# A change to a kernel

A Trainium2 kernel in raw Bass. Each change is traced through the code before it is run; then its result is given, and at the end why.

## The inputs

From the reference program:

~~~python
kernel_name = 'mk_adaln_d1_jaxref_r4_31f03b'
_drawn_inputs = setup_inputs
def setup_inputs(seed: int=0):
    np.random.seed(seed)
    _w = jnp.asarray
    def _L0_attn_setup():
        import jax, jax.numpy as jnp
        import numpy as np
        B, S, D = (8, 2048, 256)
        MIN_RAD, MAX_RAD = (0.9, 0.999)
        def _a_param_init(key, d):
            unif = jax.random.uniform(key, (d,))
            a = 0.5 * jnp.log(unif * (MAX_RAD ** 2 - MIN_RAD ** 2) + MIN_RAD ** 2)
            return jnp.log(jnp.exp(-a) - 1.0)
        key = jax.random.key(seed)
        ks = jax.random.split(key, 6)
        s = 1.0 / np.sqrt(D)
        return {'x': jax.random.normal(ks[0], (B, S, D), jnp.float32), 'W_in': jax.random.normal(ks[1], (D, D), jnp.float32) * s, 'b_in': jnp.zeros((D,), jnp.float32), 'W_gx': jax.random.normal(ks[2], (D, D), jnp.float32) * s, 'b_gx': jnp.zeros((D,), jnp.float32), 'W_ga': jax.random.normal(ks[3], (D, D), jnp.float32) * s, 'b_ga': jnp.zeros((D,), jnp.float32), 'a_param': _a_param_init(ks[4], D), 'W_out': jax.random.normal(ks[5], (D, D), jnp.float32) * s, 'b_out': jnp.zeros((D,), jnp.float32)}
    _L0_attn_in = _L0_attn_setup()
    def _L0_ffn_setup():
        import jax, jax.numpy as jnp
        import numpy as np
        N, T, D = (4, 1024, 256)
        NUM_EXPERTS = 8
        EXPERT_CAP = 2.0
        MLP_RATIO = 4
        HIDDEN = MLP_RATIO * D
        key = jax.random.key(seed)
        k1, k2, k3, k4 = jax.random.split(key, 4)
        x = jax.random.normal(k1, (N, T, D), dtype=jnp.float32)
        gate_w = jax.random.truncated_normal(k2, -2.0, 2.0, (D, NUM_EXPERTS), dtype=jnp.float32) * 0.02
        w1 = jax.random.normal(k3, (NUM_EXPERTS, D, HIDDEN), dtype=jnp.float32) * 0.02
        w2 = jax.random.normal(k4, (NUM_EXPERTS, HIDDEN, D), dtype=jnp.float32) * 0.02
        return {'x': x, 'gate_w': gate_w, 'w1': w1, 'w2': w2}
    _L0_ffn_in = _L0_ffn_setup()
    _L0_c = _w((lambda *s: np.random.randn(*s).astype(np.float32) * 0.05)(4, 256))
    _L0_wmod = _w((lambda *s: np.random.randn(*s).astype(np.float32) * 0.05)(256, 6 * 256) * 256 ** (-0.5))
    _d = {'L0_attn_x': _L0_attn_in['x'], 'L0_attn_W_in': _L0_attn_in['W_in'], 'L0_attn_b_in': _L0_attn_in['b_in'], 'L0_attn_W_gx': _L0_attn_in['W_gx'], 'L0_attn_b_gx': _L0_attn_in['b_gx'], 'L0_attn_W_ga': _L0_attn_in['W_ga'], 'L0_attn_b_ga': _L0_attn_in['b_ga'], 'L0_attn_a_param': _L0_attn_in['a_param'], 'L0_attn_W_out': _L0_attn_in['W_out'], 'L0_attn_b_out': _L0_attn_in['b_out'], 'L0_ffn_gate_w': _L0_ffn_in['gate_w'], 'L0_ffn_w1': _L0_ffn_in['w1'], 'L0_ffn_w2': _L0_ffn_in['w2'], 'L0_c': _L0_c, 'L0_wmod': _L0_wmod}
    _x0 = _d['L0_attn_x']
    _d['L0_attn_x'] = jax.random.normal(jax.random.fold_in(jax.random.key(seed), 1), (4, 2048, 256), dtype=_x0.dtype)
    del _x0
    return _d
def setup_inputs(seed=0):
    import zlib
    import numpy as np
    out = dict(_drawn_inputs(seed))
    spreads = {'L0_attn_b_in': (0.0, 0.1),
     'L0_attn_b_gx': (0.0, 0.8),
     'L0_attn_b_ga': (0.0, 0.8),
     'L0_attn_b_out': (0.0, 0.342)}
    factors = {'L0_ffn_gate_w': 8.0, 'L0_ffn_w1': 8.0, 'L0_ffn_w2': 8.0}
    for name, (base, spread) in spreads.items():
        noise = np.random.default_rng([zlib.crc32(name.encode()), seed]).standard_normal(out[name].shape)
        drawn = base * np.exp(spread * noise) if base else spread * noise
        out[name] = jnp.asarray(drawn.astype(out[name].dtype))
    for name, factor in factors.items():
        out[name] = (out[name] * factor).astype(out[name].dtype)
    return out
~~~

## The kernel

This version passes the check below. Parts that the changes do not touch are left out, as marked.

~~~python
from contextlib import ExitStack
import concourse.bass as bass
from concourse import mybir
F32 = mybir.dt.float32
F32R = mybir.dt.float32r
BF16 = mybir.dt.bfloat16
I32 = mybir.dt.int32
ALU = mybir.AluOpType
ACT = mybir.ActivationFunctionType
AX = mybir.AxisListType
P = 128
EPS = 1e-5
GATE_C = 8.0
MOD_MIN = 0.25
# ... lines 15 to 30 left out
def adaln_kernel(nc, x, W_in, b_in, W_gx, b_gx, W_ga, b_ga, a_param, W_out, b_out, gate_w, w1, w2, c, wmod, out):
    B, S, D = x.shape
    E, _, H = w1.shape
    KD = D // P
    KH = H // P
    TOK = B * S
    GT = 512
    TT = GT // P
    NG = TOK // GT
    GB = S // GT
    ST = S // P
# ... lines 42 to 55 left out
    with keep:
        def sbk(name, shape, dt=F32):
            return keep.enter_context(nc.sbuf_tensor(name, shape, dt))
        def sem(name):
            return keep.enter_context(nc.semaphore(name))
        held = [sem(f"waited_{n}") for n in ("pool", "act", "dve", "sp", "pe")]
        psum = [keep.enter_context(nc.psum_tensor(f"psum{n}", [P, 2, 512], F32)) for n in range(4)]
        ident = sbk("ident", [P, P])
        gb_bc = sbk("gb_bc", [P, B, D])
        cb1 = sbk("cb1", [P, B, KD])
        sbc = sbk("sbc", [P, B, KD])
        scores = sbk("scores", [P, B, ST, E])
        CHOSEN = ((0,), (1, 2, 3))
# ... lines 69 to 75 left out
        scratch = sbk("scratch", [P, 4 * GB * D])
# ... lines 77 to 99 left out
        psT = psum[0]
# ... lines 101 to 105 left out
        ZEROS = 8
        ZERO = TOK * D // P // ZEROS
# ... lines 108 to 136 left out
        class Choice:
# ... lines 138 to 211 left out
            def keep_slots(self):
                dve, step, v = self.dve, self.step, self.v
                at = slice(CHOSEN[self.p][0], CHOSEN[self.p][0] + v.nb)
# ... lines 215 to 245 left out
        def store_probs(sp, p):
            sp.wait_ge(q_step[p], PROBS_KNOWN)
            for j, b in enumerate(CHOSEN[p]):
                sp.dma_start(xr_dram[b][:, D + 2:].rearrange("(t p) e -> p t e", p=P),
                             views[p].probs[:, j * P:(j + 1) * P].rearrange("p (t e) -> p t e", e=E),
                             allow_slow_non_contiguous=True).then_inc(q_pz[p], 16)
# ... lines 252 to 291 left out
        def list_psum(u):
            at = 2 * P + 8 * u
# ... lines 294 to 306 left out
        def places_of(dve, u, half):
            n = u % 2
            at = slice(half * ST // 2, (half + 1) * ST // 2)
# ... lines 310 to 326 left out
        def fetch(pool, u):
# ... lines 328 to 332 left out
            if u == 0:
                pool.wait_ge(q_pz[0], 16)
                for n in range(2):
                    pool.wait_ge(r_x1s[n], 16 * (GB // 2))
# ... lines 337 to 349 left out
        def sbr(name, shape, dt=F32):
            return recur.enter_context(nc.sbuf_tensor(name, shape, dt))
# ... lines 352 to 355 left out
        W_raw = {n: sbr(f"{n}_raw", [P, KD, D])[:] for n in ("gx", "out")}
        for n, name in enumerate(("in", "ga")):
            W_raw[name] = w_raw[:, SETUP + n * KD * D:SETUP + (n + 1) * KD * D].rearrange("p (k n) -> p k n", k=KD)
        G_raw = sbr("G_raw", [P, KD, E])
# ... lines 360 to 373 stand in the diff
        Wu = [sbr(f"Wu{q}", [P, KD, D], F32R) for q in range(2)]
# ... lines 375 to 381 stand in the diff
        sb_bc = sbr("sb_bc", [P, B, E])
        ca1 = sbr("ca1", [P, B, KD])
        bias_u = sbr("bias_u", [P, B, KD])
# ... lines 385 to 412 left out
        over_d = sbr("over_d", [P, P])
        psA, psX, psO = psum[1:]
# ... lines 415 to 417 left out
        s_wm = {n: sem(f"wmod_{n}_loaded") for n in ("ln1", "ln2", "ga", "gb")}
        s_w = {n: sem(f"W_{n}_loaded") for n in ("in", "gx", "ga", "out", "gate")}
        s_b = sem("biases_loaded")
        s_bo = sem("b_out_loaded")
        s_one = sem("setup_pool")
        s_silu = sem("silu_ready")
        s_spr = sem("silu_spread")
# ... lines 425 to 428 left out
        s_wp = sem("gate_weights_in_psum")
        s_hi = sem("weights_hi_ready")
        s_lo = sem("weights_lo_ready")
        s_mod = sem("mod_products")
        s_kept = sem("mods_kept")
        s_bu = sem("bias_u_ready")
        s_bp = sem("gate_biases_in_psum")
        s_bg = sem("gate_biases_ready")
        s_sbs = sem("sb_spread")
        s_sbp = sem("score_bias_in_psum")
# ... lines 439 to 445 stand in the diff
        r_st1 = sem("stats1_read")
        r_mv1 = sem("mean_var1_ready")
        r_rs1 = sem("rstd1_steps")
# ... lines 449 to 451 left out
        r_lo = sem("hT_z_lo_ready")
# ... lines 453 to 482 left out
        with nc.Block() as block:
            @block.sync
            def _(sp):
                def load_x(g):
                    if g >= XR:
                        sp.wait_ge(r_x1, g - XR + 1)
                    sp.dma_start(x_buf[g % XR][:], rows(x_rows, g * GT)).then_inc(r_x[g % XR], 16)
                def load_mod(n, first, parts):
                    sp.dma_start(wmod_sb[:, :, first * D:(first + parts) * D],
                                 wmod[:, first * D:(first + parts) * D].rearrange("(k p) n -> p k n", p=P)).then_inc(s_wm[n], 16)
                for k in range(KD):
                    sp.dma_start(cT[:, k, :], c[:, k * P:(k + 1) * P].rearrange("b p -> p b"),
# ... lines 495 to 504 stand in the diff
                    _, _, _, d, _ = stages(s)
                    if s + 1 < NG:
                        load_x(s + 1)
                    if s == 6:
                        sp.wait_ge(s_row, 2)
                        sp.wait_ge(s_mod, 3)
                        sp.wait_ge(s_bp, 1)
                        sp.wait_ge(s_hi, 1)
# ... lines 513 to 515 left out
                    if 3 <= s < 3 + ZEROS:
                        if s == 3:
                            sp.wait_ge(s_one, 1)
                        half, part = divmod(s - 3, ZEROS // B)
                        sp.dma_start(acc_flat[half][:, part * ZERO:(part + 1) * ZERO], zero_row[:]).then_inc(s_zero, 16)
# ... lines 521 to 532 left out
            def _(pool):
                pool.memset(zero_row[:], 0.0).then_inc(s_one, 1)
                pool.memset(mhalf[:], -0.5).then_inc(s_one, 1)
                pool.memset(quarter[:], 0.25).then_inc(s_one, 1)
                pool.memset(ident[:], 0.0).then_inc(s_one, 1)
                pool.wait_ge(s_one, 4)
# ... lines 539 to 544 stand in the diff
                        pool.wait_ge(r_z1, g - 1)
                    pool.tensor_scalar(ve1[:], mv1[g % 2][:, :, 1], EPS, None, ALU.add).then_inc(r_rs1, 1)
                    pool.wait_ge(r_rs1, 2 * g + 1)
                    pool.tensor_tensor(rs1[g % 2][:], ve1[:], mhalf[:], ALU.pow).then_inc(r_rs1, 1)
                def rstd2(g):
# ... lines 550 to 552 left out
                    pool.tensor_scalar(ve2[:], x1[g % 2][:, :, D + 1], EPS, None, ALU.add).then_inc(r_rs2, 1)
                    pool.wait_ge(r_rs2, 2 * g + 1)
                    pool.tensor_tensor(x1[g % 2][:, :, D + 1], ve2[:], mhalf[:], ALU.pow).then_inc(r_rs2, 1)
                    pool.wait_ge(r_rs2, 2 * g + 2)
# ... lines 557 to 563 stand in the diff
                        pool.iota(rel[:], [[1, P]], base=P, channel_multiplier=-1).then_inc(q_con, 1)
# ... lines 565 to 573 left out
                    if d is not None:
                        rstd2(d)
                    if a is not None:
# ... lines 577 to 580 left out
            @block.scalar
# ... lines 582 to 604 stand in the diff
                    if g >= 1:
                        act.wait_ge(r_U, g)
                    for k in range(KD):
                        ins = act.activation(hT_z[0][:, k, :], psT[:, k, :], ACT.Copy, scale=ca1[:, g // GB, k:k + 1])
                    ins.then_inc(r_hi, 1)
                def keep_x1T(g):
# ... lines 611 to 613 left out
                    act.activation(x1T[:], psX[:], ACT.Copy).then_inc(r_x1T, 1)
                def gate_a(g):
                    act.wait_ge(r_A, g + 1)
                    act.wait_ge(s_bg, 2)
# ... lines 618 to 636 left out
                def gate_x(g):
# ... lines 638 to 640 left out
                    for m in range(KD):
                        ins = act.activation(tx[g % 2][:, m, :], psX[:, m, :], ACT.Tanh, bias=half_bx[:, g // GB, m:m + 1], scale=0.5)
                    ins.then_inc(r_tx, 1)
                def scale(g):
                    act.wait_ge(r_m, g + 1)
# ... lines 646 to 655 stand in the diff
                        gate_a(c_)
                        if s == PAIR_AT:
                            exp_scores(act, 0)
                        gate_x(c_)
                        scale(c_)
                        act.activation(warm[:], quarter[:], ACT.Tanh if c_ + 1 < NG else ACT.Exp)
            @block.vector
            def _(dve):
# ... lines 664 to 683 left out
                def norm1(g):
                    dve.wait_ge(r_rs1, 2 * g + 2)
                    if g >= 2:
                        dve.wait_ge(r_T1, g - 1)
                    for t in range(TT):
                        ins = dve.tensor_scalar(z1[g % 2][:, t, :], x_buf[g % XR][:, t, :], mv1[g % 2][:, t, 0:1],
                                                rs1[g % 2][:, t:t + 1], ALU.subtract, ALU.mult)
                    ins.then_inc(r_z1, 1)
                def lo_z(g):
                    dve.wait_ge(r_hi, g + 1)
                    if g >= 1:
                        dve.wait_ge(r_U, g)
                    for k in range(KD):
                        ins = dve.scalar_tensor_tensor(out=hT_z[1][:, k, :], in0=psT[:, k, :], scalar=ca1[:, g // GB, k:k + 1],
                                                       in1=hT_z[0][:, k, :].bitcast(F32), op0=ALU.mult, op1=ALU.subtract)
                    ins.then_inc(r_lo, 1)
# ... lines 700 to 726 left out
                def residual(g):
# ... lines 728 to 732 left out
                    dve.tensor_tensor(x1[g % 2][:, :, 0:D], O_tok, x_buf[g % XR][:], ALU.add).then_inc(r_x1, 1)
                    dve.wait_ge(r_x1, g + 1)
                    stats(g, x1[g % 2], st2, x1[g % 2][:, :, D:D + 2], r_st2, r_mv2)
                def clip(g):
                    dve.wait_ge(r_a2, g + 1)
                    dve.tensor_scalar(a2_t[g % 2][:], a2_t[g % 2][:], 1.0, -1.0, ALU.min, ALU.mult).then_inc(r_m, 1)
                def keep_scores(g):
# ... lines 740 to 742 left out
                    dve.tensor_tensor(s_rs[g % 2][:], S_tok, x1[g % 2][:, :, D + 1:D + 2].to_broadcast([P, TT, E]),
                                      ALU.mult).then_inc(r_sr, 1)
                    dve.wait_ge(r_sr, g + 1)
                    dve.wait_ge(s_gw, 3)
                    dve.tensor_tensor(scores[:, b, TT * q:TT * (q + 1), :], s_rs[g % 2][:],
                                      sb_bc[:, b:b + 1, :].to_broadcast([P, TT, E]), ALU.add).then_inc(r_se, 1)
# ... lines 749 to 775 stand in the diff
                    step(dve.tensor_tensor(ap["abs"][:], bcol["a"][:], ap["neg"][:], ALU.max))
# ... lines 777 to 782 stand in the diff
                    step(dve.tensor_scalar(ap["zero"][:], ap["um"][:], 0.0, None, ALU.is_equal))
                    step(dve.tensor_tensor(ap["den"][:], ap["um"][:], ap["zero"][:], ALU.add))
                    step(dve.reciprocal(ap["rec"][:], ap["den"][:]))
                    dve.wait_ge(s_exp, 2)
                    step(dve.tensor_tensor(ap["num"][:], ap["ln"][:], ap["zero"][:], ALU.add))
                    step(dve.tensor_tensor(ap["l1"][:], ap["num"][:], ap["rec"][:], ALU.mult))
                    step(dve.tensor_tensor(ap["l1"][:], ap["l1"][:], ap["exp"][:], ALU.mult))
                    step(dve.scalar_tensor_tensor(out=ap["sp"][:], in0=bcol["a"][:], scalar=0.0, in1=ap["l1"][:],
                                                  op0=ALU.max, op1=ALU.add))
# ... lines 792 to 849 stand in the diff
                    dve.wait_ge(q_conv, 1)
                    dve.tensor_scalar(same_e[:], rel7[:], 0, None, ALU.is_equal).then_inc(q_conv, 1)
                    dve.wait_ge(q_conv, 2)
                    dve.scalar_tensor_tensor(out=before_e[:], in0=rel[:], scalar=float(P), in1=same_e[:],
                                             op0=ALU.is_gt, op1=ALU.mult).then_inc(q_conv, 1)
                    dve.wait_ge(q_conv, 3)
                chosen = Choice(dve, 0)
                def bits(before, n):
                    if before is not None:
                        chosen.decide(before)
                    if n is not None:
                        chosen.compare(n)
                setup_first()
                for s in range(1, NG + 1):
                    a, c_, r_, d, e_ = stages(s)
                    n = rounds_in(s)
# ... lines 866 to 877 stand in the diff
                    bits(n[0], n[1])
                    if d is not None:
                        residual(d)
                    bits(n[1], n[2])
                    if s == NG:
# ... lines 883 to 901 stand in the diff
                        scale_w_out(s // GB)
# ... lines 903 to 907 left out
                    if e_ is not None:
# ... lines 909 to 920 left out
            def _(pe):
# ... lines 922 to 939 left out
                def on_all_partitions(out_, part):
                    for b in range(B):
                        for k in range(KD):
                            last = pe.matmul(out_[:, b // 2, (b % 2) * D:(b % 2 + 1) * D], spread[:, k, b, :],
                                             wmod_sb[:, k, part * D:(part + 1) * D], start=(k == 0), stop=(k == KD - 1))
                    last.then_inc(s_row, 1)
                def mod_columns(n, first):
                    cols = psO[:, 0, 0:4 * B].rearrange("p (j m b) -> p j m b", j=2, m=KD)
                    pe.wait_ge(s_wm[n], 16)
                    for j in range(2):
                        for m in range(KD):
                            for k in range(KD):
                                w = wmod_sb[:, k, (first + j) * D + m * P:(first + j) * D + (m + 1) * P]
                                ins = pe.matmul(cols[:, j, m, :], w, silu_c[:, k, :], start=(k == 0), stop=(k == KD - 1))
                    ins.then_inc(s_mod, 1)
                def setup_first():
# ... lines 956 to 962 left out
                    for n, ps in (("ga", psA), ("gx", psX)):
                        pe.wait_ge(s_w[n], 16)
# ... lines 965 to 968 left out
                        ins.then_inc(s_wp, 1)
                    pe.wait_ge(s_silu, 1)
                    mod_columns("ln1", 0)
                def setup_biases():
                    pe.wait_ge(s_kept, 2)
                    su = psO[:, 1, 0:KD * B].rearrange("p (m b) -> p m b", m=KD)
                    for m in range(KD):
                        for k in range(KD):
                            ins = pe.matmul(su[:, m, :], W_raw["in"][:, k, m * P:(m + 1) * P], sa[:, :, k],
                                            start=(k == 0), stop=(k == KD - 1))
                    ins.then_inc(s_mod, 1)
                    pe.wait_ge(s_bu, 1)
                    for n, w in enumerate(("ga", "gx")):
                        at = psO[:, 1, 16 * (n + 1):16 * (n + 1) + KD * B].rearrange("p (m b) -> p m b", m=KD)
                        for m in range(KD):
                            for k in range(KD):
# ... lines 985 to 1011 stand in the diff
                        pe.matmul(O_tok[:, t, :], pick[:], bias_rows[:, d // GB, :], start=True, stop=False)
                        for k in range(KD):
                            ins = pe.matmul(O_tok[:, t, :], hs[d % 2][:, k, t * P:(t + 1) * P], Wout[d // GB % 2][:, k, :],
                                            start=False, stop=(k == KD - 1))
                    ins.then_inc(r_O, 1)
                def turn_x1(g):
# ... lines 1018 to 1021 left out
                    turned(psX, x1[g % 2]).then_inc(r_T2, 1)
                def score(g):
                    pe.wait_ge(r_x1T, g + 1)
                    pe.wait_ge(r_lo, min(g + 4, NG))
                    if g == 0:
                        pe.wait_ge(s_gw, 2)
# ... lines 1028 to 1038 left out
                for s in range(1, NG + 1):
                    _, c_, _, d, e_ = stages(s)
# ... lines 1041 to 1043 left out
                    if s > PAIR_AT + 1:
                        pe.wait_ge(q_bit[0], 3 * n[0])
# ... lines 1046 to 1058 stand in the diff
                        project(d)
                    pe.wait_ge(r_lo, c_ + 1)
                    if c_ == 0:
                        pe.wait_ge(s_lo, 3)
                    else:
                        pe.wait_ge(r_p, c_)
                    channels(psA, Wa, n[0]).then_inc(r_A, 1)
                    if e_ is not None:
                        pe.wait_ge(r_x1T, e_ + 1)
                    if c_ >= 1:
                        pe.wait_ge(r_tx, c_)
                    channels(psX, Wx, n[1]).then_inc(r_X, 1)
                    if s == PAIR_AT:
                        turn_probs(pe, 0)
                    if e_ is not None:
# ... lines 1074 to 1077 left out
                    pe.wait_ge(r_ta, c_ + 1)
                    channels(psA, Wu, n[3]).then_inc(r_U, 1)
# ... lines 1080 to 1095 stand in the diff
                score(NG - 3)
                project(NG - 1)
# ... lines 1098 to 1129 left out
        f_hf = sem("hidden_ready")
        f_hh = sem("hidT_hi_ready")
# ... lines 1132 to 1137 stand in the diff
        f_ga = [sem(f"summed_rows_gathered{n}") for n in range(2)]
        f_gx = [sem(f"x1_rows_gathered{n}") for n in range(2)]
# ... lines 1140 to 1148 left out
        res_t = ([scratch[:, n * TT * D:(n + 1) * TT * D].rearrange("p (t d) -> p t d", d=D) for n in range(4)]
                 + [sbf(f"res_t{n}", [P, TT, D])[:] for n in range(2)])
        SA, SR = len(acc_t), len(res_t)
# ... lines 1152 to 1154 left out
        o_x1 = [sem(f"x1_loaded{n}") for n in range(SR)]
# ... lines 1156 to 1158 left out
        o_out = [sem(f"out_stored{n}") for n in range(SR)]
# ... lines 1160 to 1178 left out
        with nc.Block() as block:
# ... lines 1180 to 1214 left out
            def _(pool):
                def add(u):
# ... lines 1217 to 1260 left out
            def _(act):
# ... lines 1262 to 1293 left out
                def split_hi(n, q):
                    raw, parts, at = quarter_of(n % 2, q)
# ... lines 1296 to 1313 left out
                for u in range(NU):
# ... lines 1315 to 1322 left out
                    for m in range(KH):
# ... lines 1324 to 1332 left out
                        act.activation(hidT[0][:, m, :], hf[m % HF][:], ACT.Copy).then_inc(f_hh, 1)
                        k = along(u, m)
                        if k is not None:
# ... lines 1336 to 1338 left out
                            split_hi(n, q)
                weigh(NU - 1)
# ... lines 1341 to 1346 stand in the diff
                    dve.tensor_tensor(parts[1][:, at, :], raw[:, at, :], parts[0][:, at, :].bitcast(F32),
                                      ALU.subtract).then_inc(f_ws, 1)
                def finish_sum(k):
                    dve.wait_ge(o_16, k + 1)
                    dve.tensor_tensor(acc_t[k % SA], acc16[k % GB][:], gb_bc[:, k // GB:k // GB + 1, :].to_broadcast([P, TT, D]),
                                      ALU.mult).then_inc(o_pd, 1)
                    dve.wait_ge(o_pd, k + 1)
                    dve.wait_ge(o_x1[k % SR], 16 * (k // SR + 1))
                    dve.tensor_tensor(res_t[k % SR], acc_t[k % SA], res_t[k % SR], ALU.add).then_inc(o_r, 1)
                def rows_of_out(u):
                    dve.tensor_scalar(idx_out[u - DIRECT[0]][:], idx_cur[u % 4][:], UNITS[u][1] * S, None, ALU.add).then_inc(f_io, 1)
                def direct(u, t):
# ... lines 1359 to 1365 left out
                    dve.tensor_tensor(acc_l[n][:, t, :], acc_l[n][:, t, :], rows_y[n][:, t, :], ALU.add).then_inc(f_ds, 1)
# ... lines 1367 to 1369 left out
                    dve.tensor_tensor(acc_l[n][:, t, :], o16[t % 2][:], gb_bc[:, b, :], ALU.mult).then_inc(f_ds, 1)
# ... lines 1371 to 1384 left out
                def lo(u, m):
                    dve.wait_ge(f_hh, KH * u + m + 1)
                    dve.tensor_tensor(hidT[1][:, m, :], hf[m % HF][:], hidT[0][:, m, :].bitcast(F32),
                                      ALU.subtract).then_inc(f_hl, 1)
# ... lines 1389 to 1397 left out
                for u in range(NU):
                    v = u + LISTED if u + LISTED < NU else None
                    late = u == CHOSEN_IN
                    n = rounds_in(u)
# ... lines 1402 to 1407 stand in the diff
                    if late:
                        chosen.ties()
# ... lines 1410 to 1556 left out
~~~

## The check

Each version is built for the chip and then run in the instruction-level simulator with its race detector on. The run must end, and the outputs must be finite and agree with the reference within bounds. A version can fail by a data race, a semaphore race, a deadlock, NaN or inf, wrong values, a read of memory that it has not written, or a refusal by the build. The simulator fills memory that was never written with NaN and refuses most reads of bytes that still belong to an earlier tile.

## Change 1, to the kernel above

~~~diff
--- before.py
+++ after.py
@@ -360,14 +360,15 @@
         cT = sbr("cT", [P, KD, B])
         silu_c = sbr("silu_c", [P, KD, B])
         spread = sbr("spread", [P, KD, B, P])
+        spread_sb = sbr("spread_sb", [P, KD, B, P])
         sa = sbr("sa", [P, B, KD])
         bcol = {n: sbr(f"{n}_col", [P, KD]) for n in ("in", "gx", "ga", "a")}
         bout_bc = sbr("bout_bc", [P, D])
         ap = {n: sbr(f"sp_{n}", [P, KD]) for n in ("neg", "abs", "exp", "u", "ln", "um", "zero", "num", "den", "rec", "l1", "sp")}
         half_bgx = sbr("half_bgx", [P, KD])
         half_bga = sbr("half_bga", [P, KD])
-        g_sign = scratch[:, ZERO:ZERO + B * D].rearrange("p (b d) -> p b d", b=B)
-        g_mag = scratch[:, ZERO + B * D:ZERO + 2 * B * D].rearrange("p (b d) -> p b d", b=B)
+        g_sign = scratch[:, ZERO:ZERO + D]
+        g_mag = scratch[:, ZERO + D:ZERO + 2 * D]
         ga_bc = sbr("ga_bc", [P, B, D])
         WinT = sbr("WinT", [P, KD, D])
         warm = sbr("warm", [P, 1])
@@ -375,7 +376,7 @@
         Wx = [sbr(f"Wx{q}", [P, KD, D], F32R) for q in range(2)]
         Wa = [sbr(f"Wa{q}", [P, KD, D], F32R) for q in range(2)]
         Wout = [sbr(f"Wout{n}", [P, KD, D]) for n in range(2)]
-        bias_hi = sbr("bias_hi", [P, B, D], F32R)
+        bias_hi = sbr("bias_hi", [P, D], F32R)
         bias_rows = sbr("bias_rows", [P, B, D], F32R)
         pick = sbr("pick", [P, P], F32R)
         Gb = sbr("Gb", [P, B, KD, E])
@@ -439,7 +440,7 @@
         s_gw = sem("score_weights_ready")
         s_row = sem("mod_rows")
         s_ga = sem("ga_steps")
-        s_gbs = sem("gb_steps")
+        s_rk = sem("mod_rows_kept")
         s_wo = sem("W_out_steps")
         s_zero = sem("acc_zeroed")
         r_x = [sem(f"x_loaded{n}") for n in range(XR)]
@@ -495,10 +496,15 @@
                                  allow_slow_non_contiguous=True).then_inc(s_c, 16)
                 load_x(0)
                 load_mod("ln1", 0, 2)
+                for n, v in (("a", a_param), ("in", b_in), ("gx", b_gx), ("ga", b_ga)):
+                    sp.dma_start(bcol[n][:], v.rearrange("(k p) -> p k", p=P), allow_slow_non_contiguous=True).then_inc(s_b, 16)
+                sp.wait_ge(r_x[0], 16)
+                load_x(1)
                 load_mod("ln2", 3, 2)
-                load_x(1)
                 load_mod("ga", 2, 1)
+                sp.dma_start(G_raw[:], gate_w.rearrange("(k p) n -> p k n", p=P)).then_inc(s_w["gate"], 16)
                 sp.dma_start(W_raw["out"][:], W_out.rearrange("(k p) n -> p k n", p=P)).then_inc(s_w["out"], 16)
+                sp.dma_start(bout_bc[:], b_out.rearrange("(o n) -> o n", o=1).to_broadcast([P, D])).then_inc(s_bo, 16)
                 load_mod("gb", 5, 1)
                 acc_flat = [t.rearrange("(p r) d -> p (r d)", p=P) for t in acc_dram]
                 for s in range(1, LAST + 1):
@@ -539,6 +545,10 @@
                 pool.affine_select(out=ident[:], in_=ident[:], compare_op=ALU.not_equal, fill=1.0, base=0,
                                    pattern=[[-1, P]], channel_multiplier=1).then_inc(s_one, 1)
                 pool.memset(over_d[:], 1.0 / D).then_inc(s_one, 1)
+                pool.memset(pick[:].bitcast(F32), 0.0).then_inc(s_one, 1)
+                pool.wait_ge(s_one, 7)
+                for row in (0, 64):
+                    pool.memset(pick[row:row + 1].bitcast(F32), 1.0).then_inc(s_one, 1)
                 def rstd1(g):
                     pool.wait_ge(r_mv1, g + 1)
                     if g >= 2:
@@ -557,7 +567,7 @@
                     pool.tensor_tensor(ve2[:], x1[g % 2][:, :, D], x1[g % 2][:, :, D + 1], ALU.mult).then_inc(r_nm2, 1)
                     pool.wait_ge(r_nm2, 2 * g + 1)
                     pool.tensor_scalar(x1[g % 2][:, :, D], ve2[:], -1.0, None, ALU.mult).then_inc(r_nm2, 1)
-                pool.wait_ge(s_one, 5)
+                pool.wait_ge(s_one, 9)
                 for s in range(LAST + 1):
                     a, _, _, d, _ = stages(s)
                     if s == 3:
@@ -582,23 +592,19 @@
             def _(act):
                 for n, w in (("in", W_in), ("ga", W_ga), ("gx", W_gx)):
                     act.dma_start(W_raw[n][:], w.rearrange("(k p) n -> p k n", p=P)).then_inc(s_w[n], 16)
-                for n, v in (("a", a_param), ("in", b_in), ("gx", b_gx), ("ga", b_ga)):
-                    act.dma_start(bcol[n][:], v.rearrange("(k p) -> p k", p=P), allow_slow_non_contiguous=True).then_inc(s_b, 16)
-                act.dma_start(G_raw[:], gate_w.rearrange("(k p) n -> p k n", p=P)).then_inc(s_w["gate"], 16)
-                act.dma_start(bout_bc[:], b_out.rearrange("(o n) -> o n", o=1).to_broadcast([P, D])).then_inc(s_bo, 16)
                 act.wait_ge(s_c, 16 * KD)
                 act.activation(silu_c[:], cT[:], ACT.Silu).then_inc(s_silu, 1)
                 act.wait_ge(s_w["in"], 16)
                 act.activation(Wu[0][:], W_raw["in"][:], ACT.Copy).then_inc(s_hi, 1)
                 act.wait_ge(s_abs, 2)
                 act.activation(ap["exp"][:], ap["abs"][:], ACT.Exp, scale=-1.0).then_inc(s_exp, 1)
+                for n, (ps, W) in enumerate(((psA, Wa), (psX, Wx))):
+                    act.wait_ge(s_wp, n + 1)
+                    act.activation(W[0][:], ps[:, :, 0:D], ACT.Copy).then_inc(s_hi, 1)
                 act.wait_ge(s_abs, 3)
                 act.activation(ap["ln"][:], ap["u"][:], ACT.Ln).then_inc(s_exp, 1)
                 act.wait_ge(s_one, 5)
                 act.activation(warm[:], quarter[:], ACT.Tanh)
-                for n, (ps, W) in enumerate(((psA, Wa), (psX, Wx))):
-                    act.wait_ge(s_wp, n + 1)
-                    act.activation(W[0][:], ps[:, :, 0:D], ACT.Copy).then_inc(s_hi, 1)
                 def hi_z(g):
                     act.wait_ge(r_T1, g + 1)
                     act.wait_ge(s_kept, 2)
@@ -646,10 +652,17 @@
                     if g >= 1:
                         act.wait_ge(r_p, g)
                     act.activation(sc_t[:], a2_t[g % 2][:], ACT.Sqrt, bias=quarter[:, 0:1], scale=0.25).then_inc(r_sc, 1)
+                def keep_rows(n, out):
+                    act.wait_ge(s_row, n)
+                    act.activation(out[:], psO[:].rearrange("p h (q d) -> p (h q) d", d=D), ACT.Copy).then_inc(s_rk, 1)
                 for s in range(1, LAST + 1):
                     _, c_, _, _, e_ = stages(s)
                     if c_ is not None:
                         hi_z(c_)
+                    if s == 2:
+                        keep_rows(1, ga_bc)
+                    if s == 3:
+                        keep_rows(2, gb_bc)
                     if e_ is not None:
                         keep_x1T(e_)
                     if c_ is not None:
@@ -749,27 +762,35 @@
                 def lo_weights(n, hi, lo, full):
                     dve.wait_ge(s_hi, n)
                     dve.tensor_tensor(lo[:], full, hi[:].bitcast(F32), ALU.subtract).then_inc(s_lo, 1)
-                def signed(ps, out, steps, n):
-                    dve.wait_ge(s_row, n)
-                    dve.tensor_scalar(g_sign[:], ps, 0.0, 2.0, ALU.is_ge, ALU.mult).then_inc(steps, 1)
-                    dve.tensor_scalar(g_mag[:], ps, -1.0, MOD_MIN, ALU.mult, ALU.max).then_inc(steps, 1)
-                    dve.wait_ge(steps, 2)
-                    dve.tensor_tensor(g_mag[:], ps, g_mag[:], ALU.max).then_inc(steps, 1)
-                    dve.wait_ge(steps, 3)
-                    dve.scalar_tensor_tensor(out=out[:], in0=g_sign[:], scalar=-1.0, in1=g_mag[:],
-                                             op0=ALU.add, op1=ALU.mult).then_inc(steps, 1)
-                    dve.wait_ge(steps, 4)
+                def sign_ga(b):
+                    ga = ga_bc[:, b, :]
+                    at = 7 * b
+                    dve.wait_ge(s_rk, 1)
+                    dve.tensor_scalar(g_sign, ga, 0.0, 2.0, ALU.is_ge, ALU.mult).then_inc(s_ga, 1)
+                    dve.tensor_scalar(g_mag, ga, -1.0, MOD_MIN, ALU.mult, ALU.max).then_inc(s_ga, 1)
+                    dve.wait_ge(s_ga, at + 2)
+                    dve.tensor_tensor(g_mag, ga, g_mag, ALU.max).then_inc(s_ga, 1)
+                    dve.wait_ge(s_ga, at + 3)
+                    dve.scalar_tensor_tensor(out=ga, in0=g_sign, scalar=-1.0, in1=g_mag, op0=ALU.add,
+                                             op1=ALU.mult).then_inc(s_ga, 1)
+                    dve.wait_ge(s_ga, at + 4)
+                    dve.wait_ge(s_bo, 16)
+                    dve.tensor_tensor(g_mag, ga, bout_bc[:], ALU.mult).then_inc(s_ga, 1)
+                    dve.wait_ge(s_ga, at + 5)
+                    dve.tensor_copy(bias_hi[:], g_mag).then_inc(s_ga, 1)
+                    dve.wait_ge(s_ga, at + 6)
+                    dve.tensor_copy(bias_rows[0:64, b, :], bias_hi[0:64].bitcast(F32))
+                    dve.tensor_tensor(bias_rows[64:128, b, :], g_mag[64:128], bias_hi[64:128].bitcast(F32),
+                                      ALU.subtract).then_inc(s_ga, 1)
+                    dve.wait_ge(s_ga, at + 7)
                 def scale_w_out(b):
                     if b >= 2:
                         dve.wait_ge(r_O, GB * (b - 1))
                     dve.tensor_tensor(Wout[b % 2][:], W_raw["out"][:], ga_bc[:, b:b + 1, :].to_broadcast([P, KD, D]),
                                       ALU.mult).then_inc(s_wo, 1)
                 def setup_first():
-                    dve.wait_ge(s_silu, 1)
-                    dve.tensor_copy(spread[:], silu_c[:].unsqueeze(3).to_broadcast([P, KD, B, P])).then_inc(s_spr, 1)
                     dve.wait_ge(s_wt, 1)
                     dve.tensor_copy(WinT[:], psT[:, :, 0:D]).then_inc(s_wte, 1)
-                    lo_weights(1, Wu[0], Wu[1], W_raw["in"][:])
                     stats1(0)
                     dve.wait_ge(s_b, 16 * 4)
                     step(dve.tensor_scalar(ap["neg"][:], bcol["a"][:], -1.0, None, ALU.mult))
@@ -777,6 +798,17 @@
                     dve.tensor_scalar(half_bgx[:], bcol["gx"][:], 0.5, None, ALU.mult)
                     dve.tensor_scalar(half_bga[:], bcol["ga"][:], 0.5, None, ALU.mult)
                     norm1(0)
+                    cols = psO[:, 0, 0:4 * B].rearrange("p (j m b) -> p j b m", j=2, m=KD)
+                    dve.wait_ge(s_mod, 1)
+                    dve.tensor_copy(sa[:], cols[:, 0]).then_inc(s_kept, 1)
+                    dve.tensor_scalar(ca1[:], cols[:, 1], 1.0, None, ALU.add).then_inc(s_kept, 1)
+                    lo_weights(2, Wa[0], Wa[1], psA[:, :, 0:D])
+                    dve.wait_ge(s_mod, 2)
+                    dve.tensor_tensor(bias_u[:], psO[:, 1, 0:KD * B].rearrange("p (m b) -> p b m", m=KD),
+                                      bcol["in"][:].unsqueeze(1).to_broadcast([P, B, KD]), ALU.add).then_inc(s_bu, 1)
+                    softplus()
+                    lo_weights(3, Wx[0], Wx[1], psX[:, :, 0:D])
+                def softplus():
                     dve.wait_ge(s_exp, 1)
                     step(dve.tensor_scalar(ap["u"][:], ap["exp"][:], 1.0, None, ALU.add))
                     step(dve.tensor_scalar(ap["um"][:], ap["u"][:], -1.0, None, ALU.add))
@@ -792,58 +824,33 @@
                     step(dve.tensor_scalar(decay[:], ap["sp"][:], -GATE_C / 2, None, ALU.mult))
                     step(dve.tensor_scalar(decay2[:], ap["sp"][:], -GATE_C, None, ALU.mult))
                     assert done[0] == 13
-                    lo_weights(2, Wa[0], Wa[1], psA[:, :, 0:D])
-                    lo_weights(3, Wx[0], Wx[1], psX[:, :, 0:D])
-                    cols = psO[:, 0, 0:4 * B].rearrange("p (j m b) -> p j b m", j=2, m=KD)
-                    dve.wait_ge(s_mod, 1)
-                    dve.tensor_copy(sa[:], cols[:, 0]).then_inc(s_kept, 1)
-                    dve.tensor_scalar(ca1[:], cols[:, 1], 1.0, None, ALU.add).then_inc(s_kept, 1)
-                def setup_biases():
-                    dve.wait_ge(s_mod, 2)
-                    dve.tensor_tensor(bias_u[:], psO[:, 1, 0:KD * B].rearrange("p (m b) -> p b m", m=KD),
-                                      bcol["in"][:].unsqueeze(1).to_broadcast([P, B, KD]), ALU.add).then_inc(s_bu, 1)
+                def gate_biases():
                     dve.wait_ge(s_bp, 1)
                     for n, (half, out) in enumerate(((half_bga, half_ba), (half_bgx, half_bx))):
                         at = psO[:, 1, 16 * (n + 1):16 * (n + 1) + KD * B].rearrange("p (m b) -> p b m", m=KD)
                         dve.scalar_tensor_tensor(out=out[:], in0=at, scalar=0.5,
                                                  in1=half[:].unsqueeze(1).to_broadcast([P, B, KD]),
                                                  op0=ALU.mult, op1=ALU.add).then_inc(s_bg, 1)
+                def score_weights():
                     cols = psO[:, 0, 0:4 * B].rearrange("p (j m b) -> p j b m", j=2, m=KD)
                     dve.wait_ge(s_mod, 3)
                     dve.tensor_copy(sbc[:], cols[:, 0]).then_inc(s_kept, 1)
                     dve.tensor_scalar(cb1[:], cols[:, 1], 1.0, None, ALU.add).then_inc(s_kept, 1)
-                def setup_scores():
                     dve.wait_ge(s_kept, 4)
-                    dve.wait_ge(s_row, 2)
-                    dve.tensor_copy(spread[:], sbc[:].rearrange("p b k -> p k b").unsqueeze(3)
+                    dve.tensor_copy(spread_sb[:], sbc[:].rearrange("p b k -> p k b").unsqueeze(3)
                                     .to_broadcast([P, KD, B, P])).then_inc(s_sbs, 1)
                     dve.wait_ge(s_w["gate"], 16)
                     for b in range(B):
                         for k in range(KD):
                             ins = dve.tensor_scalar(Gb[:, b, k, :], G_raw[:, k, :], cb1[:, b, k:k + 1], None, ALU.mult)
                     ins.then_inc(s_gw, 1)
+                def centre_scores():
                     dve.wait_ge(s_sbp, 1)
                     for k in range(KD):
                         ins = dve.tensor_tensor(Gb[:, :, k, :], Gb[:, :, k, :],
-                                                psT[:, 1, B * E:2 * B * E].rearrange("p (b e) -> p b e", e=E), ALU.subtract)
+                                                psO[:, 1, B * E:2 * B * E].rearrange("p (b e) -> p b e", e=E), ALU.subtract)
                     ins.then_inc(s_gw, 1)
-                    dve.tensor_copy(sb_bc[:], psT[:, 1, 0:B * E].rearrange("p (b e) -> p b e", e=E)).then_inc(s_gw, 1)
-                def setup_out():
-                    signed(psO[:].rearrange("p h (q d) -> p (h q) d", d=D), ga_bc, s_ga, 1)
-                    dve.wait_ge(s_bo, 16)
-                    dve.tensor_tensor(g_mag[:], ga_bc[:], bout_bc[:].unsqueeze(1).to_broadcast([P, B, D]), ALU.mult).then_inc(s_ga, 1)
-                    dve.wait_ge(s_ga, 5)
-                    dve.tensor_copy(bias_hi[:], g_mag[:]).then_inc(s_ga, 1)
-                    dve.wait_ge(s_ga, 6)
-                    dve.tensor_copy(bias_rows[0:64], bias_hi[0:64].bitcast(F32))
-                    dve.tensor_tensor(bias_rows[64:128], g_mag[64:128], bias_hi[64:128].bitcast(F32), ALU.subtract).then_inc(s_ga, 1)
-                    dve.wait_ge(s_ga, 7)
-                    dve.memset(pick[:].bitcast(F32), 0.0).then_inc(s_ga, 1)
-                    dve.wait_ge(s_ga, 8)
-                    dve.memset(pick[0:1].bitcast(F32), 1.0)
-                    dve.memset(pick[64:65].bitcast(F32), 1.0).then_inc(s_ga, 1)
-                    dve.wait_ge(s_w["out"], 16)
-                    scale_w_out(0)
+                    dve.tensor_copy(sb_bc[:], psO[:, 1, 0:B * E].rearrange("p (b e) -> p b e", e=E)).then_inc(s_gw, 1)
                 def choice_constants():
                     dve.wait_ge(q_con, 6)
                     dve.tensor_scalar(rel7[:], rel[:], E - 1, None, ALU.bitwise_and).then_inc(q_conv, 1)
@@ -866,12 +873,15 @@
                     if s == PAIR_AT:
                         dve.wait_ge(r_se, GB)
                         chosen.shift()
+                    if s == 2:
+                        lo_z(c_)
                     if r_ is not None:
                         gated_u(r_)
-                    if c_ is not None:
+                    if s != 2:
                         lo_z(c_)
                     if s == 1:
-                        setup_biases()
+                        gate_biases()
+                        lo_weights(1, Wu[0], Wu[1], W_raw["in"][:])
                     bits(None, n[0])
                     if r_ is not None:
                         scan(r_)
@@ -883,19 +893,28 @@
                         chosen.ties()
                     if a is not None:
                         stats1(a)
+                    if s == 1:
+                        dve.wait_ge(s_silu, 1)
+                        dve.tensor_copy(spread[:], silu_c[:].unsqueeze(3).to_broadcast([P, KD, B, P])).then_inc(s_spr, 1)
+                    if s <= 2:
+                        norm1(a)
                     clip(c_)
                     if s == PAIR_AT:
                         chosen.share()
                     bits(n[2], n[3])
                     if s == NG:
                         chosen.select()
-                    if a is not None:
+                    if a is not None and s > 2:
                         norm1(a)
                     if s == 1:
-                        setup_out()
+                        score_weights()
                     if s == 2:
-                        signed(psO[:].rearrange("p h (q d) -> p (h q) d", d=D), gb_bc, s_gbs, 2)
-                        setup_scores()
+                        centre_scores()
+                        sign_ga(0)
+                        dve.wait_ge(s_w["out"], 16)
+                        scale_w_out(0)
+                    if 5 <= s < 5 + B - 1:
+                        sign_ga(s - 4)
                     if s == 4:
                         choice_constants()
                     if s % GB == 2 and 4 <= s < NG:
@@ -985,27 +1004,27 @@
                                 ins = pe.matmul(at[:, m, :], W_raw[w][:, k, m * P:(m + 1) * P], bias_u[:, :, k],
                                                 start=(k == 0), stop=(k == KD - 1))
                     ins.then_inc(s_bp, 1)
-                    mod_columns("ln2", 3)
                 def setup_scores():
                     pe.wait_ge(s_sbs, 1)
                     pe.wait_ge(s_w["gate"], 16)
-                    pe.wait_ge(r_lo, 2)
+                    pe.wait_ge(s_rk, 1)
                     for b in range(B):
                         for k in range(KD):
-                            pe.matmul(psT[:, 1, b * E:(b + 1) * E], spread[:, k, b, :], G_raw[:, k, :],
+                            pe.matmul(psO[:, 1, b * E:(b + 1) * E], spread_sb[:, k, b, :], G_raw[:, k, :],
                                       start=(k == 0), stop=(k == KD - 1))
                     pe.wait_ge(s_gw, 1)
                     pe.wait_ge(s_one, 6)
                     for k in range(KD):
-                        ins = pe.matmul(psT[:, 1, B * E:2 * B * E], over_d[:], Gb[:, :, k, :],
+                        ins = pe.matmul(psO[:, 1, B * E:2 * B * E], over_d[:], Gb[:, :, k, :],
                                         start=(k == 0), stop=(k == KD - 1))
                     ins.then_inc(s_sbp, 1)
                 def project(d):
                     pe.wait_ge(r_hs, d + 1)
                     pe.wait_ge(s_wo, d // GB + 1)
                     if d == 0:
-                        pe.wait_ge(s_ga, 9)
-                        pe.wait_ge(s_gbs, 4)
+                        pe.wait_ge(s_one, 9)
+                        pe.wait_ge(s_rk, 2)
+                    pe.wait_ge(s_ga, 7 * (d // GB + 1))
                     if d >= 1:
                         pe.wait_ge(r_x1, d)
                     for t in range(TT):
@@ -1046,13 +1065,17 @@
                     pe.wait_ge(r_z1, c_ + 1)
                     if c_ >= 1:
                         pe.wait_ge(r_lo, c_)
-                    if c_ == 2:
-                        pe.wait_ge(s_gw, 3)
                     if c_ >= 4:
                         pe.wait_ge(r_sr, c_ - 3)
                     turned(psT, z1[c_ % 2]).then_inc(r_T1, 1)
                     if s == 1:
                         setup_biases()
+                    if s == 2:
+                        pe.wait_ge(s_bg, 2)
+                        pe.wait_ge(s_kept, 4)
+                        pe.wait_ge(s_spr, 1)
+                        pe.wait_ge(s_wm["ga"], 16)
+                        on_all_partitions(psO, 2)
                     if e_ is not None:
                         turn_x1(e_)
                     if d is not None:
@@ -1080,16 +1103,12 @@
                     if s == NG:
                         sum_selected(pe, 0)
                     if s == 1:
-                        pe.wait_ge(s_bg, 2)
-                        pe.wait_ge(s_kept, 4)
-                        pe.wait_ge(s_spr, 1)
-                        pe.wait_ge(s_wm["ga"], 16)
-                        on_all_partitions(psO, 2)
+                        mod_columns("ln2", 3)
                     if s == 2:
-                        pe.wait_ge(s_ga, 4)
+                        setup_scores()
+                        pe.wait_ge(s_gw, 3)
                         pe.wait_ge(s_wm["gb"], 16)
                         on_all_partitions(psO, 5)
-                        setup_scores()
                 turn_x1(NG - 3)
                 project(NG - 2)
                 turn_slots(pe, 0)
@@ -1132,6 +1151,7 @@
         f_hl = sem("hidT_lo_ready")
         f_Y = sem("y_in_psum")
         f_y = sem("rows_y_ready")
+        f_gb = sem("gb_steps")
         f_Yh = sem("last_y_tile_in_psum")
         f_yd = sem("last_rows_y_tile_ready")
         f_io = sem("out_rows_known")
@@ -1341,6 +1361,17 @@
             @block.vector
             def _(dve):
                 chosen = Choice(dve, 1)
+                def sign_gb(b):
+                    gb = gb_bc[:, b, :]
+                    g_sign, g_mag = [res_t[SR - 2 + n][:, 0, :] for n in range(2)]
+                    dve.tensor_scalar(g_sign, gb, 0.0, 2.0, ALU.is_ge, ALU.mult).then_inc(f_gb, 1)
+                    dve.tensor_scalar(g_mag, gb, -1.0, MOD_MIN, ALU.mult, ALU.max).then_inc(f_gb, 1)
+                    dve.wait_ge(f_gb, 4 * b + 2)
+                    dve.tensor_tensor(g_mag, gb, g_mag, ALU.max).then_inc(f_gb, 1)
+                    dve.wait_ge(f_gb, 4 * b + 3)
+                    dve.scalar_tensor_tensor(out=gb, in0=g_sign, scalar=-1.0, in1=g_mag, op0=ALU.add,
+                                             op1=ALU.mult).then_inc(f_gb, 1)
+                    dve.wait_ge(f_gb, 4 * b + 4)
                 def split_lo(n, q):
                     raw, parts, at = quarter_of(n % 2, q)
                     dve.wait_ge(f_wh, 4 * n + q + 1)
@@ -1402,6 +1433,8 @@
                     work = splits_in(u)
                     rows_lo(u)
                     keep_gates(u)
+                    if E + 2 <= u < E + 2 + B:
+                        sign_gb(u - E - 2)
                     if u == 0:
                         chosen.keep_turned()
                     bits(None, n[0])
~~~

### Trace

1. The diff, in order:
   - Buffers: `spread_sb` is new. `g_sign`/`g_mag` shrink to D columns of `scratch`, and `bias_hi` shrinks to [P, D].
   - `s_gbs` becomes `s_rk`.
   - SP takes the column biases, `G_raw` and `bout_bc`. It waits `r_x[0]` before `load_x(1)`.
   - Pool builds `pick`, and `s_one` now reaches 9.
   - ACT loses those DMAs, copies `Wa`/`Wx` before Ln, and adds `keep_rows` (psO to `ga_bc`, `gb_bc`).
   - DVE: `sign_ga(b)` per batch, a reordered setup, score weights split in two, `lo_z` before `gated_u` at s=2, `norm1` earlier for s<=2.
   - PE: `ln2` at the end of s=1, row products at s=2, score setup in psO bank 1, new waits in `project`.
   - Second block: `f_gb`, and `sign_gb(b)` at u=10..13 in `res_t[SR-2]` and `res_t[SR-1]`.

2. Space. `spread_sb` adds 2*4*128*4 = 4096 bytes a partition and `bias_hi` drops 4096 to 1024, a net growth of 3072. The total cannot be formed from the printed lines.

3. `s_one`. The increments are zero_row 1, mhalf 2, quarter 3, ident 4, select 5, over_d 6, pick 7, then a wait for 7, then the two rows 8 and 9. PE's `wait_ge(s_one, 6)` still names over_d. The row memsets start at partitions 0 and 64 and follow the wait for the full clear. `project(0)` waits 9. A Pool memset into SBUF is legal.

4. SP and ACT DMAs. `s_b` collects 4*16 = 64 and DVE waits 64, so only the full count is used. `r_x[0]` reaches 16 by `load_x(0)`, issued just above the wait. `s_bo` and `s_w["gate"]` keep one writer each and are waited at 16.

5. Setup cycle. Could DVE waiting `s_mod` 2 inside `setup_first` lock with PE? PE reaches `setup_biases` at s=1 after `r_z1` 1 and `turned(psT, ...)`. DVE has issued `norm1(0)` and both `s_kept` increments before that wait. Before it also stands `lo_weights(2)`, which needs `s_hi` 2. ACT gives that after Exp, which needs `s_abs` 2, issued before `norm1(0)`, and after `s_wp` 1 from PE's own setup. PE then writes `su`, `s_mod` becomes 2, DVE gives `s_bu`, and PE gives `s_bp`. ACT's Ln waits `s_abs` 3 from `softplus()`; `s_wp` 2 precedes it on ACT and comes from `setup_first` on PE. No cycle.

6. `s_lo`. The increments are now Wa, Wx, Wu. PE at c_=0 waits for all three before `channels(psA, Wa, ...)`. The third is issued at DVE s=1 after `lo_z(0)` and `gate_biases()`. `lo_z(0)` needs `r_hi` 1 from `r_T1` 1, and `gate_biases` needs `s_bp` 1; both come before PE's `s_lo` wait. All DVE reads of psA and psX are under the count 3, and `decay` precedes the Wx increment, so the gate inputs stay ordered.

7. W_raw["in"] reuse. SP at s=6 waits `s_row` 2, `s_mod` 3, `s_bp` 1, `s_hi` 1. `lo_weights(1)` now runs after `s_bp`, so that wait no longer covers its read. Is the read exposed? `s_row` 2 is PE's second row product, issued after `pe.wait_ge(s_gw, 3)`; that increment is on DVE at s=2, far after the subtraction, and PE had waited `s_lo` 3 too. The read is covered through `s_row`.

8. psO, in order:
   - `ln1` in bank 0 is read before `s_kept` 2, which `setup_biases` waits.
   - `su` and the gate biases sit in bank 1; `ln2` at the end of s=1 writes bank 0 only, so a concurrent DVE read of bank 1 meets another bank.
   - The row product at s=2 waits `s_bg` 2, `s_kept` 4, `s_spr` 1. DVE issues all three in s=1; `score_weights` needs `s_mod` 3, which PE issues before entering s=2.
   - ACT reads the rows after `s_row` 1 and gives `s_rk` 1. `setup_scores` waits `s_rk` 1 before writing bank 1 columns 0..63.
   - DVE's `centre_scores` reads after `s_sbp`; PE waits `s_gw` 3 before the next product, and `project(0)` waits `s_rk` 2.
   
   Each matmul group opens with start and finishes before the next, so the bank-wide clear the Trainium skill's PSUM page describes takes no live partial sum.

9. s=2 and s=3 progress. DVE's `lo_z(1)` waits `r_hi` 2 and `r_U` 1. PE issued `r_U` 1 in s=1, and ACT's `hi_z(1)` needs `r_T1` 2, fed by `norm1(1)` in DVE's s=1. ACT's `keep_rows(1)` sits before its gates and depends on a product PE issues before `channels`. `norm1(2)` stands before `clip(1)` and needs `r_rs1` 6, from Pool's `rstd1(2)` after `stats1(2)` just above. The old code required the gb rows, produced at the end of PE's s=2, before `project(0)`, so d=0 is no earlier than s=3. ACT's `keep_rows(2)` then follows `hi_z(2)`, whose `r_T1` 3 PE gives ahead of `project`. `lo_z` loses its None guard, but c_ is 0 at s=1 and NG-1 at s=NG.

10. `sign_ga`. Seven increments per b: 1, 2, 3, 4, 5, 6, 7, at offsets 0, 7, 14, 21. `project` waits 7*(d//GB+1): 7 at d=0, 14 at d=4, 28 at the last batch. b=1 is signed at s=5 and `scale_w_out(1)` runs at s=6; b=2 and b=3 at s=6 and s=7, before s=10 and s=14. The uncounted copy of `bias_rows[0:64]` precedes the counted one on DVE; VectorE's queue is strict FIFO by the Trainium skill's TensorE page. Both inputs of the subtraction start at partition 64. `ZERO` is 8192*256/128/8 = 2048, so the pair uses scratch columns 2048..2559 of 4096, above the zero-row range. Other users of `scratch` at s=5..7 are on left-out lines.

11. Scores. `spread_sb` is written after `s_kept` 4 and announced by `s_sbs`; `spread` is no longer overwritten. The removed `r_lo` 2 and c_==2 waits guarded psT bank 1, which the score setup no longer uses. Gb's in-place subtraction follows `s_sbp`, after PE's reads.

12. `sign_gb`. gb_bc holds raw rows until u=10+b; `finish_sum(k)` needs batch k//GB signed. Batch 0 has E=8 expert units, so its sums cannot close before u=7 has been computed and scattered. The call sites are left out. Slots 4 and 5 of `res_t` first serve k=4 and k=5, batch 1; a load prefetched before u=13 would collide, but the SP lines are left out. The waits 4*b+2, 4*b+3 and 4*b+4 match four increments each. The first block's end separates ACT's write of gb_bc from these reads.

13. No printed line yields a fault. The riskiest new accesses are `res_t[SR-2+n]` at u=10..13, whose loads are unseen, and the psO reuse at s=2, closed by `pe.wait_ge(s_rk, 1)` and `pe.wait_ge(s_gw, 3)`. The lost order on W_raw["in"] is replaced by `s_row` 2. The forecast is a pass, with leftover risk of a race on `res_t` or `scratch`, or of space.

Verdict before the run: it passes the check (chance of passing: 77 in 100).

### Result

The version passed the check.

## Why change 1 passed

A near version failed with a data race:

~~~text
RaceCondition: Serialization hazard (Pool instruction with Q7 core 0 writing SBUF partitions 64-79 then Pool instruction with Q7 core 4 writing SBUF partitions 64-79): the earlier instruction is Pool instruction #14 and engine Pool is only synchronized with Pool instructions through #12 when the current instruction issues; two Q7 cores both reading, or both writing, the same 16 SBUF partitions at the same time can corrupt data and hang the Pool engine (seen on trn2 hardware). Make the Pool engine wait for the earlier instruction's completion before it issues the current one.
Earlier instruction:
[cut]
~~~

From that version to this one:

~~~diff
--- before.py
+++ after.py
@@ -568,5 +568,5 @@
                     pool.wait_ge(r_nm2, 2 * g + 1)
                     pool.tensor_scalar(x1[g % 2][:, :, D], ve2[:], -1.0, None, ALU.mult).then_inc(r_nm2, 1)
-                pool.wait_ge(s_one, 5)
+                pool.wait_ge(s_one, 9)
                 for s in range(LAST + 1):
                     a, _, _, d, _ = stages(s)
@@ -599,11 +599,11 @@
                 act.wait_ge(s_abs, 2)
                 act.activation(ap["exp"][:], ap["abs"][:], ACT.Exp, scale=-1.0).then_inc(s_exp, 1)
+                for n, (ps, W) in enumerate(((psA, Wa), (psX, Wx))):
+                    act.wait_ge(s_wp, n + 1)
+                    act.activation(W[0][:], ps[:, :, 0:D], ACT.Copy).then_inc(s_hi, 1)
                 act.wait_ge(s_abs, 3)
                 act.activation(ap["ln"][:], ap["u"][:], ACT.Ln).then_inc(s_exp, 1)
                 act.wait_ge(s_one, 5)
                 act.activation(warm[:], quarter[:], ACT.Tanh)
-                for n, (ps, W) in enumerate(((psA, Wa), (psX, Wx))):
-                    act.wait_ge(s_wp, n + 1)
-                    act.activation(W[0][:], ps[:, :, 0:D], ACT.Copy).then_inc(s_hi, 1)
                 def hi_z(g):
                     act.wait_ge(r_T1, g + 1)
@@ -807,4 +807,5 @@
                     dve.tensor_tensor(bias_u[:], psO[:, 1, 0:KD * B].rearrange("p (m b) -> p b m", m=KD),
                                       bcol["in"][:].unsqueeze(1).to_broadcast([P, B, KD]), ALU.add).then_inc(s_bu, 1)
+                    softplus()
                     lo_weights(3, Wx[0], Wx[1], psX[:, :, 0:D])
                 def softplus():
@@ -880,5 +881,4 @@
                         lo_z(c_)
                     if s == 1:
-                        softplus()
                         gate_biases()
                         lo_weights(1, Wu[0], Wu[1], W_raw["in"][:])
~~~

The easiest place to break is Pool's setup. `pool.memset(pick[row:row + 1].bitcast(F32), 1.0)` with row 64 starts at partition 64, so Q7 core 0 writes partitions 64-79. An instruction starting at partition 0 gives that range to core 4. The deciding rule, from the message, is that two cores must not both write the same 16 partitions at once. The Trainium skill's GPSIMD page adds that consecutive Pool instructions are no barrier between cores.

The clear before it is closed by `pool.wait_ge(s_one, 7)`. The instruction after it is closed by `pool.wait_ge(s_one, 9)`: only nine increments exist, and the row-64 memset gives the last.

The near version waited for 5 there. The message reports core 0, then core 4, on 64-79. The earlier instruction is likely the row-64 memset; the later is likely `rstd1(0)`'s `ve1` write. In the starting kernel DVE built `pick`, so 5 sufficed.

The other differing lines close a likely deadlock (not run). In the near version DVE would wait for `s_hi` 2 in `lo_weights(2, ...)`. ACT would wait for `s_abs` 3 before the `Wa` copy, and `softplus()`, which supplies it, came only at s == 1. Now ACT copies first and `softplus()` runs in `setup_first`.

On a chip. No chip run of this version is shown, and a pass in the simulator leaves that open.

The trace in hindsight. The forecast was right, but the trace missed the risk that the near version shows. Step 3 covered the clear by the wait for 7 and `project(0)`, yet never asked which core writes partitions 64-79 or what Pool issues after the row memsets; step 1 left out the change from 5 to 9. Step 5 soundly closed the setup cycle.

Step 2 is false: "a net growth of 3072". `spread_sb` adds 4096 bytes and `bias_hi` saves 3072, so those two net 1024.

Steps 10 and 12 rested on left-out lines: other users of `scratch`, and the loads and call sites around `res_t`. Step 12's time for batch 0's sums was a guess. The pass settles these for the simulator only; space is settled by the build, which accepted the version.

To carry over. When a Pool instruction that starts at a nonzero partition is added, check that Pool waits for completion between it and each Pool instruction, before or after it, whose cores map differently onto the same 16 partitions where both write or both read them. When copies and steps are reordered across two engines, follow each engine's waits in issue order for a cycle.
